# A change to a kernel

A Trainium2 kernel in Tile for eight cores. Each change is traced through the code before it is run; then its result is given, and at the end why.

## The inputs

From the reference program:

~~~python
kernel_name = 'mk_adj_resnorm_d4_adj_r2_f6f165'
~~~

The reference program's inputs, by name, type and shape, before any split over the cores:

~~~text
x: bfloat16 [4096, 128]
adj: bfloat16 [4096, 4096]
L0_gnn_W1: bfloat16 [128, 128]
L0_gnn_f1: bfloat16 [4096]
L0_gnn_W2: bfloat16 [128, 128]
L0_gnn_f2: bfloat16 [4096]
L1_gnn_beta: bfloat16 [1]
L2_gnn_W_msg: bfloat16 [128, 128]
L2_gnn_b_msg: bfloat16 [128]
L2_gnn_W_ih: bfloat16 [384, 128]
L2_gnn_W_hh: bfloat16 [384, 128]
L2_gnn_b_ih: bfloat16 [384]
L2_gnn_b_hh: bfloat16 [384]
L3_gnn_W_self: bfloat16 [128, 128]
L3_gnn_W_neigh: bfloat16 [128, 128]
~~~

## The kernel

This version passes the check below.

~~~python
import concourse.bass as bass
from concourse import mybir
from concourse.replica_groups import CoreAddress, get_dma_mask_from_physical, logical_to_physical_core_id
F32 = mybir.dt.float32
BF16 = mybir.dt.bfloat16
ALU = mybir.AluOpType
ACT = mybir.ActivationFunctionType
ENG = mybir.EngineType
ROWS = ("core_a", "core_b", "hbm")
GROUP = [list(range(8))]
EPS = 1e-5
EPS_N = 1e-7 * EPS / (128.0 + 1e-7)
CHUNKS = ((0, 1), (1, 1), (2, 2))
OUTS = ((0, 2), (2, 1), (3, 1))
def input_shard_spec():
    return {
        "adj": (ROWS, None),
        "L0_gnn_f1": (ROWS,),
        "L0_gnn_f2": (ROWS,),
    }
def kernel(tc, ins, outs):
    nc = tc.nc
    x, adj, out = ins["x"], ins["adj"], outs[0]
    V, S, T, G = nc.vector, nc.scalar, nc.tensor, nc.gpsimd
    with (
        tc.sbuf_pool(name="const", bufs=1) as const,
        tc.sbuf_pool(name="work", bufs=2) as work,
        tc.psum_pool(name="accp", bufs=1) as accp,
    ):
        ones = const.tile([128, 128], BF16, name="ones")
        V.memset(ones[:], 1.0)
        ident = const.tile([128, 128], BF16, name="ident")
        G.affine_select(out=ident[:], in_=ones[:], compare_op=ALU.is_equal, fill=0.0, base=0,
                        pattern=[[-1, 128]], channel_multiplier=1)
        epsc = const.tile([128, 1], F32, name="epsc")
        V.memset(epsc[:], EPS)
        mhalf = const.tile([128, 4], F32, name="mhalf")
        V.memset(mhalf[:], -0.5)
        adjn = const.tile([128, 8, 4, 512], BF16, name="adjn")
        xall = const.tile([128, 8, 4, 128], BF16, name="xall")
        adjv = adj[:, :].rearrange("(p t) (r c) -> p r t c", t=4, c=512)
        xv = x[:, :].rearrange("(r p t) d -> p r t d", p=128, t=4)
        w = {}
        def load_w(eng, *ks):
            for k in ks:
                w[k] = const.tile([128, 128], BF16, name=k)
                eng.dma_start(out=w[k][:], in_=ins[k][:, :])
        f1 = const.tile([128, 4], BF16, name="f1")
        def load_adj(r, a=0, b=4):
            nc.sync.dma_start(out=adjn[:, r, a:b, :], in_=adjv[:, r, a:b, :])
        def load_x(r):
            nc.sync.dma_start(out=xall[:, r, :, :], in_=xv[:, r, :, :])
        for r in range(8):
            if r == 6:
                nc.sync.dma_start(out=f1[:], in_=ins["L0_gnn_f1"][:].rearrange("(p t) -> p t", t=4))
                load_w(nc.sync, "L0_gnn_W1")
            if r == 7:
                load_x(7)
            load_adj(r, 0, 2)
            load_adj(r, 2, 4)
            if r < 7:
                load_x(r)
        load_w(nc.sync, "L0_gnn_W2")
        f2 = const.tile([128, 4], BF16, name="f2")
        nc.sync.dma_start(out=f2[:], in_=ins["L0_gnn_f2"][:].rearrange("(p t) -> p t", t=4))
        beta = const.tile([128, 1], BF16, name="beta")
        nc.sync.dma_start(out=beta[:], in_=ins["L1_gnn_beta"][:].unsqueeze(0).to_broadcast([128, 1]))
        for k in ("L2_gnn_W_ih", "L2_gnn_W_hh"):
            w[k] = const.tile([128, 3, 128], BF16, name=k)
            nc.sync.dma_start(out=w[k][:], in_=ins[k][:, :].rearrange("(g p) d -> p g d", p=128))
        load_w(nc.sync, "L2_gnn_W_msg", "L3_gnn_W_self", "L3_gnn_W_neigh")
        pid = nc.sync.partition_id()
        xloc = const.tile([128, 4, 128], BF16, name="xloc")
        nc.sync.dma_start(out=xloc[:], in_=x[bass.ds(pid * 512, 512), :].rearrange("(p t) d -> p t d", t=4))
        bmsg = const.tile([128, 1], BF16, name="bmsg")
        nc.sync.dma_start(out=bmsg[:], in_=ins["L2_gnn_b_msg"][:].rearrange("(p o) -> p o", o=1))
        bih = const.tile([128, 3], BF16, name="bih")
        nc.sync.dma_start(out=bih[:], in_=ins["L2_gnn_b_ih"][:].rearrange("(g p) -> p g", p=128))
        bhh = const.tile([128, 3], BF16, name="bhh")
        nc.sync.dma_start(out=bhh[:], in_=ins["L2_gnn_b_hh"][:].rearrange("(g p) -> p g", p=128))
        brow = const.tile([128, 384], BF16, name="brow")
        G.memset(brow[:], 0.0)
        nc.sync.dma_start(out=brow[0:1, :], in_=ins["L2_gnn_b_ih"][:].unsqueeze(0))
        nc.sync.dma_start(out=brow[1:2, :], in_=ins["L2_gnn_b_hh"][:].unsqueeze(0))
        AT = const.tile([128, 8, 4, 512], BF16, name="AT")
        ET = const.tile([128, 8, 4, 512], BF16, name="ET")
        sets = []
        for k in range(3):
            sets.append([const.tile([128, 8, n * 130], BF16, name="g%d_%d" % (k, c)) for c, (_, n) in enumerate(CHUNKS)])
        names = {"s1": 0, "xw2": 1, "s2": 0, "xn": 1, "x1": 2, "x2": 0, "x3": 1, "fin": 2}
        wid = {n: (130 if n in ("x1", "xw2") else 128) for n in names}
        chs = {n: (OUTS if n == "fin" else CHUNKS) for n in names}
        gfull = {n: [sets[s][c] for c in range(3)] for n, s in names.items()}
        gat = {n: [gfull[n][c][:, :, 0:chs[n][c][1] * wid[n]] for c in range(3)] for n in names if n != "fin"}
        mine = {n: [const.tile([128, chs[n][c][1], wid[n]], BF16, name="m_%s%d" % (n, c)) for c in range(3)] for n in names}
        for n in ("x2", "x3"):
            mine[n] = [mine[n][c][:] for c in range(2)] + [mine[n][2][:, k:k + 1, :] for k in range(2)]
            gat[n] = gat[n][:2] + [gfull[n][2][:, :, k * 128:(k + 1) * 128] for k in range(2)]
        gfull["fin"] = [sets[2][2], sets[0][2], sets[0][2]]
        gat["fin"] = [sets[2][2][:, :, 0:256], sets[0][2][:, :, 0:128], sets[0][2][:, :, 128:256]]
        fin_sems = [4 * list(names).index("fin") + c for c in range(3)]
        for c in range(3):
            V.memset(mine["x1"][c][:, :, 128:130], 1.0)
            V.memset(mine["xw2"][c][:, :, 128:130], 1.0)
        cc_cm = tc.collective(replica_groups=GROUP, shared_outs=[g[:] for s in sets for g in s], sems=4 * len(names))
        cc = cc_cm.__enter__()
        order = list(names)
        def gather(n, c):
            sem = cc.sems[order.index(n) * 4 + c]
            inc = cc.remote_dma_broadcast_einops(gat[n][c], mine[n][c][:, :, :].rearrange("p t d -> p (t d)"),
                                                 remote_sem=sem, repeat="R p f -> S p R f")
            cc.wait_inc(sem, inc, acquire=[gat[n][c]])
        def xj(n, c, r, tt):
            wd = wid[n]
            return gfull[n][c][:, r, tt * wd:(tt + 1) * wd]
        plan = []
        def at(t, fn, *a):
            plan.append((t, len(plan), fn, a))
        def chain(t, steps):
            for d, fn in steps:
                at(t, fn)
                t += d + 0.2
            return t
        def run():
            for t, _, fn, a in sorted(plan, key=lambda e: e[:2]):
                fn(*a)
        pools = {}
        def open_pool(key, **kw):
            cm = tc.psum_pool(name=key, **kw)
            pools[key] = (cm, cm.__enter__())
        def close_pool(key):
            pools.pop(key)[0].__exit__(None, None, None)
        def bank(shape, dt, name):
            return pools["pp"][1].tile(shape, dt, name=name, tag="pp")
        ms = tc.manual_schedule(engines={ENG.PE, ENG.DVE, ENG.Activation, ENG.Pool})
        ms.__enter__()
        open_pool("pp", bufs=4)
        wtmp = const.tile([128, 4], BF16, name="wtmp")
        S.activation(wtmp[:], ones[:, 0:4], ACT.Exp)
        pwarm = bank([128, 512], F32, "pwarm")
        for k in range(23):
            T.matmul(pwarm[:, 0:128], ones[:], ones[:], start=True, stop=True)
        acc1 = [accp.tile([128, n * 128], F32, name="a%d" % c, tag="a%d" % c) for c, (_, n) in enumerate(CHUNKS)]
        amx = const.tile([128, 4, 512], BF16, name="amx")
        def load_tr(r, h):
            if r == 7 and h == 1:
                for g in range(2):
                    pt = bank([128, 2, 256], BF16, "pt")
                    for t in range(2):
                        for q in range(2):
                            T.transpose(pt[:, q, t * 128:(t + 1) * 128], adjn[:, r, 2 * h + t, 2 * g + q:512:4], ident[:])
                    (V.tensor_copy if g else S.copy)(AT[:, r, 2 * g:2 * g + 2, 256:512], pt[:])
                return
            pt = bank([128, 4, 256], BF16, "pt")
            for t in range(2):
                for q in range(4):
                    T.transpose(pt[:, q, t * 128:(t + 1) * 128], adjn[:, r, 2 * h + t, q:512:4], ident[:])
            o = AT[:, r, :, h * 256:(h + 1) * 256]
            if h == 0:
                V.tensor_copy(o, pt[:])
            else:
                S.copy(o, pt[:])
        def load_max(r):
            if r == 1:
                V.tensor_tensor(amx[:], adjn[:, 0, :, :], adjn[:, 1, :, :], ALU.max)
            elif r > 1:
                V.tensor_tensor(amx[:], amx[:], adjn[:, r, :, :], ALU.max)
        def load_mm(r, gs):
            for g in gs:
                t0, nt = CHUNKS[g]
                for t in range(4):
                    T.matmul(acc1[g][:], xall[:, r, t, :], AT[:, r, t, t0 * 128:(t0 + nt) * 128],
                             start=(r == 0 and t == 0), stop=(r == 7 and t == 3))
        load_tr(0, 0)
        load_tr(0, 1)
        for r in range(1, 7):
            load_tr(r, 0)
            load_tr(r, 1)
            load_max(r)
            load_mm(r - 1, (0, 1, 2))
        load_tr(7, 0)
        load_max(7)
        load_mm(6, (0, 1))
        T1 = 20.0
        MM = 0.066
        def proj_chain(n, wt, c, accs, relu, scale):
            t0, nt = CHUNKS[c]
            h = {}
            def a():
                h["y"] = work.tile([128, nt * 128], BF16, name="yT%d" % c)
                if relu:
                    V.tensor_scalar(h["y"][:], accs[c][:], 0.0, None, ALU.max)
                elif c < 2:
                    S.copy(h["y"][:], accs[c][:])
                else:
                    V.tensor_copy(h["y"][:], accs[c][:])
            def b():
                h["p"] = bank([128, nt, 128], F32, "ps")
                for k in range(nt):
                    T.matmul(h["p"][:, k, :], h["y"][:, k * 128:(k + 1) * 128], wt[:], start=True, stop=True)
            def d():
                if scale is None:
                    V.tensor_copy(mine[n][c][:, :, 0:128], h["p"][:])
                else:
                    V.tensor_tensor(mine[n][c][:, :, 0:128], h["p"][:],
                                    scale[:, t0:t0 + nt].unsqueeze(2).to_broadcast([128, nt, 128]), ALU.mult)
                gather(n, c)
            return [(0.26, a), (0.1, b), (0.26, d)]
        at(T1, load_mm, 7, (0,))
        at(T1 + 0.26, load_mm, 7, (1,))
        at(T1 + 0.52, load_mm, 6, (2,))
        at(T1 + 1.04, load_tr, 7, 1)
        at(T1 + 2.1, load_mm, 7, (2,))
        for c, off in enumerate((0.45, 0.75, 2.8)):
            chain(T1 + off, proj_chain("s1", w["L0_gnn_W1"], c, acc1, False, f1))
        def stage(n, natural, T0, posts, width=128, seeded=None, gaps=(0, 0), planned=False, extra=(0,) * 4, fine=False):
            accs = []
            gs = [(t * 128, 128) for t in range(4)] if natural else [(t0 * 128, k * 128) for t0, k in CHUNKS]
            def mm(g, c, r, tt, st, sp):
                if not accs:
                    accs.extend(accp.tile([128, width if natural else wd_], F32, name="a%d" % q, tag="a%d" % q)
                                for q, (_, wd_) in enumerate(gs))
                if seeded and st:
                    seeded(g, accs)
                a = AT[:, r, CHUNKS[c][0] + tt, gs[g][0]:gs[g][0] + gs[g][1]]
                st = st and not seeded
                if natural:
                    T.matmul(accs[g][:], a, gfull[n][c][:, r, tt * wid[n]:tt * wid[n] + width], start=st, stop=sp)
                else:
                    T.matmul(accs[g][:], xj(n, c, r, tt), a, start=st, stop=sp)
            t = T0
            done = []
            parts = [(0, (0,)), (1, (0,))] + ([(2, (0,)), (2, (1,))] if fine else [(2, (0, 1))])
            for p, (c, tts) in enumerate(parts):
                if p:
                    t += gaps[p - 1]
                for g in range(len(gs)):
                    for tt in tts:
                        for r in range(8):
                            at(t, mm, g, c, r, tt, p == 0 and r == 0, p == len(parts) - 1 and tt == 1 and r == 7)
                            t += gs[g][1] / 128 * MM * ((1, 1.5, 1.9)[g] if fine and not natural and p == 3 else 1)
                    if p == len(parts) - 1:
                        t += extra[g]
                        done.append(t)
            for k, td in enumerate(done):
                (put if planned else chain)(td + (0.0 if planned else 0.2), posts(k, accs))
            return t
        def warm(t0, t1, every, pool, tag):
            h = {}
            def go():
                if not h:
                    h["t"] = pool().tile([128, 128], F32, name="wm", tag=tag)
                T.matmul(h["t"][:], ones[:], ones[:], start=True, stop=True)
            t = t0
            while t < t1:
                at(t, go)
                t += every
        am = const.tile([128, 4], BF16, name="am")
        amrow = const.tile([128, 512], BF16, name="amrow")
        bwrow = const.tile([128, 512], BF16, name="bwrow")
        bw = const.tile([128, 4], BF16, name="bw")
        hold = {}
        def spread(key, src, dst):
            def a():
                d = work.tile([128, 4, 128], BF16, name="dg")
                V.tensor_tensor(d[:], ident[:].unsqueeze(1).to_broadcast([128, 4, 128]),
                                src[:].unsqueeze(2).to_broadcast([128, 4, 128]), ALU.mult)
                hold[key] = d
            def b():
                hold[key, 1] = bank([128, 512], F32, "pr")
                T.matmul(hold[key, 1][:], ones[:], hold[key][:].rearrange("p t d -> p (t d)"), start=True, stop=True)
            def c():
                V.tensor_copy(dst[:], hold[key, 1][:])
            return [(0.4, a), (0.5, b), (0.4, c)]
        def rm1():
            V.tensor_tensor(amx[:, :, 0:256], amx[:, :, 0:256], amx[:, :, 256:512], ALU.max)
            V.tensor_tensor(amx[:, :, 0:128], amx[:, :, 0:128], amx[:, :, 128:256], ALU.max)
            V.tensor_reduce(am[:], amx[:, :, 0:128], mybir.AxisListType.X, ALU.max)
        f2f = const.tile([128, 4], F32, name="f2f")
        def bw1():
            V.tensor_copy(f2f[:], f2[:])
            c2 = work.tile([128, 4], F32, name="c2")
            V.tensor_scalar(c2[:], am[:], 1.0, 1e9, ALU.subtract, ALU.mult)
            V.tensor_tensor(c2[:], c2[:], c2[:], ALU.mult)
            b2 = work.tile([128, 3], F32, name="b2")
            V.tensor_copy(b2[:, 0:1], beta[:])
            V.tensor_scalar(b2[:, 1:2], beta[:], b2[:, 0:1], float(2.0 ** 50), ALU.mult, ALU.mult)
            V.tensor_scalar(b2[:, 2:3], beta[:], 1.0 / (128.0 + 1e-7), None, ALU.mult)
            V.tensor_scalar(bw[:], c2[:], b2[:, 1:2], b2[:, 2:3], ALU.is_lt, ALU.mult)
        difs = {}
        def f_dif(r, h, eng):
            d = work.tile([128, 2, 512], BF16, name="dif", bufs=4)
            eng.tensor_tensor(d[:], AT[:, r, 2 * h:2 * h + 2, :], amrow[:].unsqueeze(1).to_broadcast([128, 2, 512]), ALU.subtract)
            difs[r, h] = d
        def f_exp(r, h):
            S.activation(ET[:, r, 2 * h:2 * h + 2, :], difs[r, h][:], ACT.Exp, scale=1e9)
        todo = [(r, h) for h in range(2) for r in range(8)]
        def exps(t, k, eng=V):
            for q in range(k):
                if todo:
                    rh = todo.pop(0)
                    at(t, f_dif, *rh, eng)
                    t += 0.65 if eng is V else 1.9
                    at(t + 0.15, f_exp, *rh)
        wT = const.tile([128, 7, 128], BF16, name="wT")
        bmsgf = const.tile([128, 1], F32, name="bmsgf")
        bin_ = const.tile([128, 1], F32, name="bin_")
        bhn = const.tile([128, 1], F32, name="bhn")
        cen = const.tile([128, 128], BF16, name="cen")
        wsi = const.tile([128, 2, 128], BF16, name="wsi")
        w3h = const.tile([128, 384], BF16, name="w3h")
        w15 = const.tile([128, 384], BF16, name="w15")
        def gc1():
            pw = bank([128, 8, 128], BF16, "pw")
            T.transpose(pw[:, 0, :], w["L2_gnn_W_msg"][:], ident[:])
            for g in range(3):
                T.transpose(pw[:, 1 + g, :], w["L2_gnn_W_ih"][:, g, :], ident[:])
                T.transpose(pw[:, 4 + g, :], w["L2_gnn_W_hh"][:, g, :], ident[:])
            hold["pw"] = pw
        def gc1v():
            V.tensor_copy(wT[:], hold["pw"][:, 0:7, :])
            V.tensor_scalar(cen[:], ident[:], 1.0 / 128.0, None, ALU.subtract)
            V.tensor_copy(wsi[:, 0, :], w["L3_gnn_W_neigh"][:])
            V.tensor_tensor(wsi[:, 1, :], w["L3_gnn_W_self"][:], ident[:], ALU.add)
        def gc2():
            pc = bank([128, 3, 128], F32, "pc")
            T.matmul(pc[:, 0, :], cen[:], ident[:], start=True, stop=True)
            T.matmul(pc[:, 1, :], cen[:], wsi[:, 0, :], start=True, stop=True)
            T.matmul(pc[:, 2, :], cen[:], wsi[:, 1, :], start=True, stop=True)
            V.tensor_scalar(w3h[:], pc[:].rearrange("p a b -> p (a b)"), 0.5, None, ALU.mult)
            V.tensor_scalar(w15[:], pc[:].rearrange("p a b -> p (a b)"), 1.5, None, ALU.mult)
            V.tensor_copy(bmsgf[:], bmsg[:])
            V.tensor_copy(bin_[:], bih[:, 2:3])
            V.tensor_scalar(bhn[:], bhh[:, 2:3], 0.5, None, ALU.mult)
        rdeg = const.tile([128, 4], F32, name="rdeg")
        T2 = T1 + 3.5
        at(T1 + 3.2, gc1)
        at(T1 + 3.8, rm1)
        chain(T1 + 5.5, spread("am", am, amrow))
        exps(T2 + 3.9, 1, G)
        exps(T2 + 4.1, 2)
        T3 = stage("s1", False, T2, lambda c, accs: proj_chain("xw2", w["L0_gnn_W2"], c, accs, True, None))
        exps(T2 + 7.6, 1)
        def post3(t, accs):
            c = min(t, 2)
            def a():
                V.tensor_scalar(mine["s2"][c][:, t - CHUNKS[c][0], :], accs[t][:, 0:128], f2f[:, t:t + 1], None, ALU.mult)
                if t != 2:
                    gather("s2", c)
            def b():
                V.tensor_scalar(rdeg[:, t:t + 1], accs[t][:, 128:129], 1.0, None, ALU.max)
            return [(0.3, a), (0.1, b)]
        at(T3 + 1.2, bw1)
        exps(T3 + 1.6, 2, G)
        exps(T3 + 2.1, 2)
        at(T3 + 3.4, gc1v)
        at(T3 + 4.2, gc2)
        T4 = stage("xw2", True, T3, post3, width=129)
        for q in range(3):
            exps(T4 - 2.8 + 1.06 * q, 1)
        chain(T4 + 0.5, spread("bw", bw, bwrow))
        exps(T4 + 0.9, 1, G)
        at(T4 + 1.0, lambda: V.reciprocal(rdeg[:], rdeg[:]))
        exps(T4 + 2.0, 5)
        qT = const.tile([128, 512], BF16, name="qT")
        def bn(z, key):
            hold[key, "st"] = work.tile([128, 6], F32, name="st", bufs=6)
            V.bn_stats(hold[key, "st"][:], z)
        def aggr(key):
            hold[key] = work.tile([128, 2], F32, name="mv", bufs=8)
            V.bn_aggr(hold[key][:], hold[key, "st"][:])
        def add_eps(o, key, eps):
            V.tensor_scalar(o, hold[key][:, 1:2], float(eps), None, ALU.add)
        def pow_(key, k):
            hold[key, "rs"] = work.tile([128, k], F32, name="rs%d" % k, bufs=6)
            G.tensor_tensor(hold[key, "rs"][:], hold[key, "ve"][:], mhalf[:, 0:k], ALU.pow)
        def ve(key, k):
            hold[key, "ve"] = work.tile([128, k], F32, name="ve%d" % k, bufs=6)
        def norm(o, z, key, r):
            V.tensor_scalar(o, z, hold[key][:, 0:1], r, ALU.subtract, ALU.mult)
        def put(t, steps):
            for o, fn in steps:
                at(t + o, fn)
        def post4(t, accs):
            c = min(t, 2)
            k = t - CHUNKS[c][0]
            key = ("4", t)
            pair = ("4p", c)
            sl = slice(t * 128, (t + 1) * 128)
            h = {}
            def b():
                aggr(key)
                ve(key, 1)
                add_eps(hold[key, "ve"][:], key, EPS_N)
                if t != 3:
                    ve(pair, 1 if t < 2 else 2)
                add_eps(hold[pair, "ve"][:, max(t - 2, 0):max(t - 1, 1)], key, EPS)
            def d():
                h["xn"] = work.tile([128, 128], BF16, name="xn")
                norm(h["xn"][:], accs[t][:], key, hold[key, "rs"][:])
            def e():
                if t < 2:
                    h["pt"] = bank([128, 128], BF16, "ptq")
                else:
                    h["pt"] = accp.tile([128, 128], BF16, name="ptq%d" % t, tag="a%d" % (t - 2))
                T.transpose(h["pt"][:], h["xn"][:], ident[:])
            def f():
                (S.copy if t < 2 else V.tensor_copy)(mine["xn"][c][:, k, :], h["pt"][:])
                if t != 2:
                    gather("xn", c)
            def g():
                V.tensor_tensor(qT[:, sl], h["pt"][:], bwrow[:, sl], ALU.mult)
            def i():
                norm(mine["x1"][c][:, k, 0:128], accs[t][:], key, hold[pair, "rs"][:, max(t - 2, 0):max(t - 1, 1)])
                if t != 2:
                    gather("x1", c)
            o = 1.06 * (t - 3)
            steps = [(o + 0.2, lambda: bn(accs[t][:], key)), (o + 0.53, b), (o + 0.95, lambda: pow_(key, 1)), (o + 1.65, d),
                     (o + 2.12, e), (o + 2.4, f), (o + 2.45, g), ((-0.45, 1.3, 3.9, 4.2)[t], i)]
            if t != 2:
                steps.append(((-1.65, 0.45, 0, 2.95)[t], lambda: pow_(pair, 2 if t == 3 else 1)))
            return [(a - o, fn) for a, fn in steps]
        T5 = stage("s2", True, T4, post4, planned=True,
                   seeded=lambda g, accs: T.matmul(accs[g][:], ident[:], xloc[:, g, :], start=True, stop=False))
        att_cm = tc.sbuf_pool(name="att", bufs=3)
        def open_att():
            close_pool("pp")
            open_pool("sps", bufs=2, reuse_waits="tile")
            pools["att"] = (att_cm, att_cm.__enter__())
        oacc = []
        def open_o():
            oacc.extend(accp.tile([128, 129], F32, name="o%d" % t, tag="a%d" % t) for t in range(4))
        units = []
        for half in range(2):
            for c in range(2):
                for r in (0, 4):
                    units.append((half * 256, 2, [(c, r + q, 0) for q in range(4)]))
            if half == 0:
                for r in (0, 2, 4, 6):
                    units.append((0, 2, [(2, r + q // 2, q % 2) for q in range(4)]))
        for t in (2, 3):
            for r in (0, 4):
                units.append((t * 128, 1, [(2, r + q // 2, q % 2) for q in range(8)]))
        nu = len(units)
        Ps = {}
        def scores(k):
            i0, nt, bl = units[k]
            sp = pools["sps"][1].tile([128, len(bl), nt * 128], F32, name="sp", tag="sp")
            for q, (c, r, tt) in enumerate(bl):
                T.matmul(sp[:, q, :], xj("xn", c, r, tt), qT[:, i0:i0 + nt * 128], start=True, stop=True)
            e = pools["att"][1].tile([128, len(bl), nt * 128], BF16, name="e")
            S.activation(e[:], sp[:], ACT.Exp)
            Ps[k] = e
        def mask(k):
            i0, nt, bl = units[k]
            e = Ps[k]
            P = pools["att"][1].tile([128, len(bl), nt * 128], BF16, name="P")
            c, r, _ = bl[0]
            if c < 2:
                V.tensor_tensor(P[:], e[:], ET[:, r:r + 4, c, i0:i0 + nt * 128], ALU.mult)
            else:
                V.tensor_tensor(P[:].rearrange("p (a b) i -> p a b i", b=2), e[:].rearrange("p (a b) i -> p a b i", b=2),
                                ET[:, r:r + len(bl) // 2, 2:4, i0:i0 + nt * 128], ALU.mult)
            Ps[k] = P
        first = [True] * 4
        def pv_mm(k):
            i0, nt, bl = units[k]
            for t in range(i0 // 128, i0 // 128 + nt):
                lastu = max(q for q in range(nu) if units[q][0] <= t * 128 < units[q][0] + units[q][1] * 128)
                o = t * 128 - i0
                for q, (c, r, tt) in enumerate(bl):
                    T.matmul(oacc[t][:], Ps[k][:, q, o:o + 128], gfull["x1"][c][:, r, tt * 130:tt * 130 + 129],
                             start=first[t], stop=(k == lastu and q == len(bl) - 1))
                    first[t] = False
        TA = T5 + 1.0
        UN = 1.06
        tk = lambda k: TA + UN * k
        at(TA - 0.1, open_att)
        at(tk(2) + 0.35, open_o)
        for k in range(nu):
            at(tk(k), scores, k)
            at(tk(k) + (1.75 if k < nu - 1 else 1.45), mask, k)
            at(tk(k) + 2.52, pv_mm, k)
        T6 = tk(nu - 1) + 3.05
        x2T = const.tile([128, 512], BF16, name="x2T")
        def post5(T0, ts, slack=0.0):
            n = len(ts)
            key = ("5", ts[0])
            zs = {}
            def a(t):
                zs[t] = work.tile([128, 128], F32, name="z", bufs=4)
                zs[t, 1] = work.tile([128, 1], F32, name="rz", bufs=4)
                V.reciprocal(zs[t, 1][:], oacc[t][:, 128:129])
            def b(t):
                c = min(t, 2)
                V.scalar_tensor_tensor(zs[t][:], oacc[t][:, 0:128], zs[t, 1][:], mine["x1"][c][:, t - CHUNKS[c][0], 0:128], ALU.mult, ALU.add)
            def d(k):
                if k == 0:
                    ve(key, n)
                add_eps(hold[key, "ve"][:, k:k + 1], ("5", ts[k], 1), EPS)
            def e(k):
                t = ts[k]
                zs[t, 2] = work.tile([128, 128], BF16, name="x2n", bufs=3)
                norm(zs[t, 2][:], zs[t][:], ("5", t, 1), hold[key, "rs"][:, k:k + 1])
            def scratch(t, dt, name):
                if t < 2:
                    return accp.tile([128, 128], dt, name="%s%d" % (name, t), tag="a%d" % t)
                return bank([128, 128], dt, name)
            def f(t):
                zs[t, 3] = scratch(t, BF16, "pt")
                T.transpose(zs[t, 3][:], zs[t, 2][:], ident[:])
            def g(t):
                V.tensor_copy(x2T[:, t * 128:(t + 1) * 128], zs[t, 3][:])
            def i(t):
                zs[t, 4] = scratch(t, F32, "px")
                T.matmul(zs[t, 4][:], x2T[:, t * 128:(t + 1) * 128], wT[:, 0, :], start=True, stop=True)
            def j(t):
                V.tensor_copy(mine["x2"][t][:, 0, :], zs[t, 4][:])
                gather("x2", t)
            for k, t in enumerate(ts):
                at(T0 + 0.08 * k, a, t)
                at(T0 + 0.25 + 0.3 * k, b, t)
                at(T0 + 0.65 + 0.3 * k, lambda t: bn(zs[t][:], ("5", t, 1)), t)
                at(T0 + 1.0 + 0.3 * k, lambda t: aggr(("5", t, 1)), t)
                at(T0 + 1.2 + 0.3 * k, d, k)
                o = T0 + 2.3 + 0.3 * k + slack
                for q, (dt_, fn) in enumerate(((0, e), (0.45, f), (0.75, g), (1.1, i), (1.4, j))):
                    at(o + dt_, fn, k if q == 0 else t)
            at(T0 + 1.45 + 0.3 * (n - 1), pow_, key, n)
        post5(tk(7) + 3.2, (0, 1), 1.0)
        post5(tk(13) + 3.55, (2,))
        post5(tk(15) + 3.2, (3,))
        def close_att():
            close_pool("sps")
            open_pool("pp", bufs=4, reuse_waits="tile")
        at(T6, close_att)
        hn = const.tile([128, 512], BF16, name="hn")
        def prep6(t):
            sl = slice(t * 128, (t + 1) * 128)
            h = {}
            def a():
                h["ph"] = bank([128, 128], F32, "ph")
                T.matmul(h["ph"][:], wT[:, 6, :], x2T[:, sl], start=True, stop=True)
            def b():
                S.activation(hn[:, sl], h["ph"][:], ACT.Identity, scale=0.5, bias=bhn[:])
            return [(0, a), (0.3, b)]
        for t, o in enumerate((0.5, 0.8, 3.5, 5.5)):
            put(T6 + o, prep6(t))
        s3 = const.tile([128, 4, 128], F32, name="s3")
        def post6(c, accs):
            steps = []
            for k in range(CHUNKS[c][1]):
                steps += gru(CHUNKS[c][0] + k, accs, c, k, (0, 0.3, 0, 1.0)[CHUNKS[c][0] + k])
            return steps
        def gru(t, accs, c, k, lag):
            sl = slice(t * 128, (t + 1) * 128)
            h = {}
            def wt(key, dt):
                h[key] = work.tile([128, 128], dt, name=key, bufs=3)
                return h[key]
            def relu():
                S.activation(wt("msg", BF16)[:], accs[c][:, k * 128:(k + 1) * 128], ACT.Relu, bias=bmsgf[:])
            def pre():
                h["p"] = accp.tile([128, 3, 128], F32, name="gates%d" % t, tag="a%d" % (3, 0, 1, 2)[t])
                h["z3"] = bank([128, 384], F32, "z3")
                T.matmul(h["z3"][:], x2T[:, sl], w15[:], start=True, stop=False)
                for g in range(2):
                    T.matmul(h["p"][:, g, :], wT[:, 4 + g, :], x2T[:, sl], start=(g == 0), stop=False)
                    T.matmul(h["p"][:, g, :], brow[:, g * 128:(g + 1) * 128], ones[:], start=False, stop=False)
            def rz():
                for g in range(2):
                    T.matmul(h["p"][:, g, :], wT[:, 1 + g, :], h["msg"][:], start=False, stop=(g == 1))
            def trz():
                h["trz"] = work.tile([128, 2, 128], BF16, name="trz", bufs=3)
                S.activation(h["trz"][:], h["p"][:, 0:2, :], ACT.Tanh, scale=0.5)
            def v():
                V.tensor_tensor(wt("v", BF16)[:], h["trz"][:, 0, :], hn[:, sl], ALU.mult)
            def pv():
                T.matmul(h["p"][:, 2, :], wT[:, 3, :], h["msg"][:], start=True, stop=False)
                T.matmul(h["p"][:, 2, :], ident[:], hn[:, sl], start=False, stop=False)
                T.matmul(h["p"][:, 2, :], ident[:], h["v"][:], start=False, stop=True)
            def ozg():
                G.tensor_tensor(wt("u", BF16)[:], h["trz"][:, 1, :], x2T[:, sl], ALU.mult)
                G.tensor_scalar(wt("oz", BF16)[:], h["trz"][:, 1, :], -1.0, 1.0, ALU.mult, ALU.add)
            def nt():
                S.activation(wt("nT", BF16)[:], h["p"][:, 2, :], ACT.Tanh, bias=bin_[:])
            def z3g():
                T.matmul(h["z3"][:], h["u"][:], w3h[:], start=False, stop=False)
            def et():
                V.tensor_tensor(wt("eT", BF16)[:], h["oz"][:], h["nT"][:], ALU.mult)
            def z3e():
                T.matmul(h["z3"][:], h["eT"][:], w3h[:], start=False, stop=True)
            def var():
                bn(h["z3"][:, 0:128], ("6", t))
            def var2():
                aggr(("6", t))
                ve(("6", t), 1)
                add_eps(hold[("6", t), "ve"][:], ("6", t), EPS)
            def x3():
                V.tensor_scalar(mine["x3"][t][:, 0, :], h["z3"][:, 128:256], hold[("6", t), "rs"][:], None, ALU.mult)
                gather("x3", t)
            def st():
                S.activation(s3[:, t, :], h["z3"][:, 256:384], ACT.Copy, scale=hold[("6", t), "rs"][:])
            o = (0.2, 0.25, 0.9, 1.25, 1.65, 1.95, 1.7, 2.2, 2.35, 2.7, 2.95, 3.4, 3.75, 4.2, 4.8, 5.0)
            fns = (relu, pre, rz, trz, v, pv, ozg, nt, z3g, et, z3e, var, var2, lambda: pow_(("6", t), 1), x3, st)
            return [(a + (lag if q else 0), fn) for q, (a, fn) in enumerate(zip(o, fns))]
        T7 = stage("x2", False, T6, post6, gaps=(0, 0, 0.3), planned=True, fine=True)
        outv = out[:, :].rearrange("(r p t) d -> p r t d", p=128, t=4)
        def post7(t, accs):
            c = max(t - 1, 0)
            key = ("7", t)
            h = {}
            def a():
                h["z"] = work.tile([128, 128], F32, name="z", bufs=4)
                V.scalar_tensor_tensor(h["z"][:], accs[t][:], rdeg[:, t:t + 1], s3[:, t, :], ALU.mult, ALU.add)
            def d():
                h["sd"] = work.tile([128, 1], F32, name="sd", bufs=4)
                S.activation(h["sd"][:], hold[key][:, 1:2], ACT.Sqrt, bias=epsc[:])
            def e():
                V.reciprocal(h["sd"][:], h["sd"][:])
            def f():
                norm(mine["fin"][c][:, t - OUTS[c][0], :], h["z"][:], key, h["sd"][:])
            return [(0.2, a), (0.6, lambda: bn(h["z"][:], key)), (0.95, lambda: aggr(key)), (1.2, d), (1.6, e), (1.8, f)]
        at(T7 + 7.5, lambda: S.activation(wtmp[:], ones[:, 0:4], ACT.Sqrt))
        warm(T7 + 0.1, T7 + 3.6, 0.13, lambda: accp, "a3")
        stage("x3", True, T7 + 3.6, post7, gaps=(0, 0), planned=True)
        print('PLAN', T2, T3, T4, T5, TA, T6, T7)
        run()
        for arm in tc.SwitchCoreId([ENG.Pool], n=512):
            rank = arm.logical % 8
            phys = [logical_to_physical_core_id(arm.logical - rank + r, arm.node_id_4) for r in range(8)]
            masks = [get_dma_mask_from_physical(p, phys[0]) for p in phys]
            first = CoreAddress.from_physical(phys[0])
            for c in range(3):
                sem = cc.sems[fin_sems[c]]
                cc.remote_dma(gat["fin"][c][:, rank, :], mine["fin"][c][:, :, :].rearrange("p t d -> p (t d)"), remote_sem=sem,
                              pid=first.pnc, routing_id=first.rid, dma_engine_mask=masks[rank])
                if rank == 0:
                    cc.wait_inc(sem, sum(m.bit_count() for m in masks), acquire=[gat["fin"][c]])
        for c in range(2):
            nc.sync.dma_start(out=outv[:, :, 2 * c:2 * c + 2, :],
                              in_=gfull["fin"][c][:, :, 0:256].rearrange("p r (t d) -> p r t d", d=128))
        ms.__exit__(None, None, None)
        pools["att"][0].__exit__(None, None, None)
        cc_cm.__exit__(None, None, None)
        close_pool("pp")
~~~

## The check

Each version is built for the chip and then run in the instruction-level simulator with its race detector on. The run must end, and the outputs must be finite and agree with the reference within bounds. A version can fail by a data race, a semaphore race, a deadlock, NaN or inf, wrong values, a read of memory that it has not written, or a refusal by the build. The simulator fills memory that was never written with NaN and refuses most reads of bytes that still belong to an earlier tile. Tile gives a tile its slot at its first write; tiles of one tag take their slots in the order in which the code first writes them, while other ready work may be reordered; a deadlock over slots is found when the kernel is built. The race detector takes semaphore waits and drains, with what follows from them, as order. Queue order serves between TensorE's matmuls and transposes, except in the row-tile case below; on another engine it does not order a compute instruction's write after an earlier compute instruction's read, whatever the distance. It also counts as data races, when nothing orders them, two engines on one PSUM bank and 32-partition quadrant, reads included; two matmuls from different row tiles of one tiling mode into one bank and quadrant; and two Pool instructions in which different Q7 cores both read or both write the same 16 partitions, the cores being counted from each operand's start partition. A wait on an engine's compute instruction covers its earlier compute instructions. Most reads of SBUF or PSUM bytes last written under another tensor's name are refused, padding included.

## Change 1, to the kernel above

~~~diff
--- before.py
+++ after.py
@@ -124,6 +124,19 @@
         def run():
             for t, _, fn, a in sorted(plan, key=lambda e: e[:2]):
                 fn(*a)
+        def greedy(t0, ops):
+            end, free, left = {}, {}, dict(ops)
+            while left:
+                cand = []
+                for n, (prio, eng, dur, deps, fn) in left.items():
+                    if all(d in end for d in deps):
+                        s = max([free.get(eng, t0), t0] + [end[d] + (0.13 if ops[d][1] == eng else 0.2) * (eng != "PE" or ops[d][1] != eng) for d in deps])
+                        cand.append((s, prio, n))
+                s, _, n = min(cand)
+                _, eng, dur, _, fn = left.pop(n)
+                at(s, fn)
+                end[n] = free[eng] = s + dur
+            return end
         pools = {}
         def open_pool(key, **kw):
             cm = tc.psum_pool(name=key, **kw)
@@ -213,7 +226,7 @@
         at(T1 + 2.1, load_mm, 7, (2,))
         for c, off in enumerate((0.45, 0.75, 2.8)):
             chain(T1 + off, proj_chain("s1", w["L0_gnn_W1"], c, acc1, False, f1))
-        def stage(n, natural, T0, posts, width=128, seeded=None, gaps=(0, 0), planned=False, extra=(0,) * 4, fine=False):
+        def stage(n, natural, T0, posts, width=128, seeded=None, gaps=(0, 0), planned=False, extra=(0,) * 4, fine=False, tail=None):
             accs = []
             gs = [(t * 128, 128) for t in range(4)] if natural else [(t0 * 128, k * 128) for t0, k in CHUNKS]
             def mm(g, c, r, tt, st, sp):
@@ -234,11 +247,13 @@
             for p, (c, tts) in enumerate(parts):
                 if p:
                     t += gaps[p - 1]
+                if tail and p == 3:
+                    return tail(t, lambda g, r: mm(g, 2, r, 1, False, r == 7), accs)
                 for g in range(len(gs)):
                     for tt in tts:
                         for r in range(8):
                             at(t, mm, g, c, r, tt, p == 0 and r == 0, p == len(parts) - 1 and tt == 1 and r == 7)
-                            t += gs[g][1] / 128 * MM * ((1, 1.5, 1.9)[g] if fine and not natural and p == 3 else 1)
+                            t += gs[g][1] / 128 * MM
                     if p == len(parts) - 1:
                         t += extra[g]
                         done.append(t)
@@ -547,12 +562,17 @@
         for t, o in enumerate((0.5, 0.8, 3.5, 5.5)):
             put(T6 + o, prep6(t))
         s3 = const.tile([128, 4, 128], F32, name="s3")
-        def post6(c, accs):
-            steps = []
-            for k in range(CHUNKS[c][1]):
-                steps += gru(CHUNKS[c][0] + k, accs, c, k, (0, 0.3, 0, 1.0)[CHUNKS[c][0] + k])
-            return steps
-        def gru(t, accs, c, k, lag):
+        def tail6(T0, mm, accs):
+            ops = {}
+            for g, d in enumerate((MM, MM, 2 * MM)):
+                for r in range(0, 8, 2):
+                    ops["mm", g, r] = ((-1, 0.5, 2.5)[g], "PE", 2 * d, [("mm", g, r - 2)] if r else [], lambda g=g, r=r: (mm(g, r), mm(g, r + 1)))
+            for t in range(4):
+                c = min(t, 2)
+                for n, (eng, d, deps, fn) in gru(t, accs, c, t - c).items():
+                    ops[n, t] = (t, eng, d, [k if isinstance(k, tuple) else (k, t) for k in deps], fn)
+            return greedy(T0, ops)
+        def gru(t, accs, c, k):
             sl = slice(t * 128, (t + 1) * 128)
             h = {}
             def wt(key, dt):
@@ -601,10 +621,26 @@
                 gather("x3", t)
             def st():
                 S.activation(s3[:, t, :], h["z3"][:, 256:384], ACT.Copy, scale=hold[("6", t), "rs"][:])
-            o = (0.2, 0.25, 0.9, 1.25, 1.65, 1.95, 1.7, 2.2, 2.35, 2.7, 2.95, 3.4, 3.75, 4.2, 4.8, 5.0)
-            fns = (relu, pre, rz, trz, v, pv, ozg, nt, z3g, et, z3e, var, var2, lambda: pow_(("6", t), 1), x3, st)
-            return [(a + (lag if q else 0), fn) for q, (a, fn) in enumerate(zip(o, fns))]
-        T7 = stage("x2", False, T6, post6, gaps=(0, 0, 0.3), planned=True, fine=True)
+            return {
+                "relu": ("ACT", 0.25, [("mm", c, 6)], relu),
+                "pre": ("PE", 0.46, ([("relu", t - 1)] if t else []) + ([("relu", 3)] if t == 3 else []), pre),
+                "rz": ("PE", 0.13, ["relu", "pre"], rz),
+                "trz": ("ACT", 0.27, ["rz"], trz),
+                "v": ("DVE", 0.13, ["trz"], v),
+                "ozg": ("POOL", 0.64, ["trz"], ozg),
+                "pv": ("PE", 0.2, ["v", "trz"], pv),
+                "nt": ("ACT", 0.25, ["pv"], nt),
+                "z3g": ("PE", 0.2, ["ozg"], z3g),
+                "et": ("DVE", 0.13, ["ozg", "nt"], et),
+                "z3e": ("PE", 0.2, ["et", "z3g"], z3e),
+                "var": ("DVE", 0.2, ["z3e"], var),
+                "var2": ("DVE", 0.4, ["var"], var2),
+                "pow": ("POOL", 0.5, ["var2"], lambda: pow_(("6", t), 1)),
+                "x3": ("DVE", 0.26, ["pow"], x3),
+                "st": ("ACT", 0.25, ["x3"], st),
+            }
+        E6 = stage("x2", False, T6, None, gaps=(0, 0, 0.3), fine=True, tail=tail6)
+        T7 = E6["x3", 0] + 1.4
         outv = out[:, :].rearrange("(r p t) d -> p r t d", p=128, t=4)
         def post7(t, accs):
             c = max(t - 1, 0)
@@ -621,10 +657,10 @@
             def f():
                 norm(mine["fin"][c][:, t - OUTS[c][0], :], h["z"][:], key, h["sd"][:])
             return [(0.2, a), (0.6, lambda: bn(h["z"][:], key)), (0.95, lambda: aggr(key)), (1.2, d), (1.6, e), (1.8, f)]
-        at(T7 + 7.5, lambda: S.activation(wtmp[:], ones[:, 0:4], ACT.Sqrt))
-        warm(T7 + 0.1, T7 + 3.6, 0.13, lambda: accp, "a3")
-        stage("x3", True, T7 + 3.6, post7, gaps=(0, 0), planned=True)
-        print('PLAN', T2, T3, T4, T5, TA, T6, T7)
+        at(E6["st", 3] + 0.1, lambda: S.activation(wtmp[:], ones[:, 0:4], ACT.Sqrt))
+        warm(E6["pre", 3] + 0.05, T7, 0.13, lambda: accp, "a3")
+        stage("x3", True, T7, post7, gaps=(0, 0), planned=True)
+        print('PLAN', T6, T7, {k: round(v-E6['mm',0,6],2) for k,v in E6.items()})
         run()
         for arm in tc.SwitchCoreId([ENG.Pool], n=512):
             rank = arm.logical % 8
~~~

### Trace

1. The hunks in order.
 - `greedy(t0, ops)` is new: a Python list scheduler that calls `at(s, fn)` and returns end times. It touches no memory.
 - `stage(...)` gains `tail`. At part index 3 it returns `tail(t, lambda g, r: mm(g, 2, r, 1, False, r == 7), accs)`. The 1.5 and 1.9 time factors go.
 - `post6` becomes `tail6`: 12 pairs of x2 matmuls into a0, a1 and a2, plus the ops of four `gru` calls.
 - `gru` returns a dict of engine, duration, deps and function. The function bodies (gates in a3, a0, a1, a2; `z3` in `pp`) are untouched.
 - `T7 = E6["x3", 0] + 1.4`. The x3 stage starts at T7, the warm matmuls on a3 start after `pre` 3, and the Sqrt warm follows `st` 3.

2. Does the Python run? Gru entries are `(eng, d, deps, fn)` and are rebuilt as `(t, eng, d, deps, fn)`, which `greedy` unpacks as five. String deps become `(k, t)`, and tuples such as `("mm", c, 6)` and `("relu", t - 1)` are existing keys. `min(cand)` compares tuple names with strings first, so ties never compare unlike types. Every dep has a producer and no cycle exists, so `cand` is never empty. `posts=None` is never called, because part 3 returns before the loop over `done`. The late-bound names are safe: `lambda g=g, r=r` binds early, and `t` in the `pow_` lambda is an argument of `gru`.

3. Are all x2 products still accumulated? Parts 0, 1 and 2 emit c=0, c=1 and (2, tt 0), with start only at p=0, r=0. The tail emits tt=1 for r = 0,1 then 2,3, 4,5, 6,7, chained by deps, with stop at r=7. That is 32 matmuls per group, the same set as before. The other stages have three parts at most, so p never reaches 3 there.

4. When does the tail begin? One tt costs 4·8·0.066 = 2.112, so the tail's t0 is T6 + 6.336 + 0.3 = T6 + 6.636. The last x2 gather, `j` for t=3, is at tk(15)+3.2+2.3+1.4 = T6 + 3.85. The last `prep6` step is at T6 + 5.8. Both precede the tail, so x2 chunk 3, `x2T` and `hn` are written before they are read in code order.

5. Greedy by hand, relative to t0 (start times).
 - mm(0,·) at 0 to 0.528, `pre`0 0.528, `relu`0 0.728, mm(1,0) 0.988, mm(1,2) 1.12, `rz`0 1.252, mm(1,4) 1.382, mm(1,6) 1.514, `trz`0 1.582.
 - `pre`1 1.646, `relu`1 1.852, `v`0 and `ozg`0 2.052, mm(2,0) 2.106, `rz`1 2.37, `pv`0 2.5, `pre`2 and `trz`1 2.7, `nt`0 2.97.
 - `z3g`0 3.16, mm(2,2) 3.36, `pv`1 3.624, `z3e`0 3.824, `nt`1 4.024, mm(2,4) 4.224, mm(2,6) 4.488, `z3e`1 4.804.
 - `relu`2 4.952, `relu`3 5.202, `rz`2 5.402, `pre`3 5.652 (end 6.112), `x3`0 5.934 (end 6.194), `rz`3 6.112, `pv`2 about 6.53, `trz`3 about 6.64, `x3`1 about 6.83, `nt`2 about 6.93.
 - `pv`3 about 7.44, `z3g`2 7.64, `nt`3 and `z3e`2 about 7.84, `z3g`3 8.11, `z3e`3 8.77, `pow`2 9.17, `x3`2 9.90, `pow`3 10.10, `x3`3 10.80, `st`3 11.26 (end 11.51).
 T7 is 7.594.

6. Could the a0 to a2 slots be retaken too soon? `pre`1 takes a0 and depends on `relu`0, the only reader of accs[0]. `pre`2 takes a1 after `relu`1. `pre`3 takes a2, and both halves of accs[2] are read by `relu`2 and `relu`3, both listed as deps of `pre` 3. `pre`0 takes a3, left by oacc[3], which was last read near T6 + 0.4. Each previous reader is emitted first.

7. Could the warm tile on a3 block PE? It starts at 6.162. The gates of t=0 on a3 are last written by `pv`0 at 2.5 and last read by `nt`0 at 2.97. Both are emitted earlier and neither depends on anything behind the warm matmuls. The last warm comes before 7.594.

8. Now the x3 stage starts while units 2 and 3 are unfinished, so does its accumulator claim collide? Each group takes 0.528 in part 0.
 - g0 writes a0 at 7.594; gates 1 end with `nt`1 at 4.02.
 - g1 writes a1 at 8.12; gates 2 end with `nt`2 at 6.93.
 - g2 writes a2 at 8.65; gates 3 end with `nt`3 at 7.84.
 - g3 writes a3 at 9.18; the warm tile is finished.
 The tightest is a2, and its last reader is still emitted first. `nt`3 needs `pv`3 at 7.44, ahead of the stage on the PE queue.

9. Does any x3 matmul come before its gather? Part 0 is at 7.594 against gather 0 at 5.934. Part 1 is at 9.706 against gather 1 at 6.83. Part 2 is at 11.818 against gathers 2 at 9.90 and 3 at 10.80. All precede their reads, the last by about one unit.

10. Can a wait on x3 chunk 0 stall PE for ever? Matmuls from 7.594 wait for all cores' chunk 0, and `z3e`2, `z3g`3 and `z3e`3 queue behind them. Chunk 0 needs only ops before 6.2 on each core, so the wait is met. Part 1 needs chunk 1, which needs `z3e`1 at 4.8. Chunks 2 and 3 need `z3e`2 and `z3e`3, both emitted before part 1 at 9.706. No cycle forms, even if the receive wait sits on the Pool queue.

11. The `pp` slots: the four `z3` tiles fill bufs=4 in order 0 to 3. Earlier occupants (`ph`, `pt`, `px`) are consumed before the tail, and no later `bank` call follows. `work` tags with bufs=3: `msg` 3 at 5.20 follows `pv`0; `trz` 3 follows `v`0 and `ozg`0; `eT` 3 follows `z3e`0; `nT` 3 follows `et`0. `rs1` with six slots holds four here.

12. PSUM flags: `pre` starts gate 0 with first_mm and gate 1 without; `pv` uses start=True in the same bank. The Trainium skill's PSUM page says first_mm clears bits over the bank and leaves data. `pv` depends on `v` and `trz`, hence on the finished `rz`, so no open sum is lost. The `z3` start sits in `pre`, before `z3g` and `z3e`. `z3e` lists `z3g` and `et`, so its stop is last.

13. Remote overwrite: x3 lands in set 1 where xn was. A core sends x3 chunk 0 only after mm(0,6), which needs x2 chunk 3 from every core, sent after that core's last attention unit and so after its xn reads. Fin 1 and 2 land in x2's chunk 2; fin needs every x3 chunk, and a core's chunk 2 follows its mm(2,6). No semaphore index changes.

14. Tail of x3: `post7` for t=0 reads `s3` at about 11.818+1.056+0.2 = 13.07, after `st`3 at 11.26. The Sqrt warm at 11.61 follows every Tanh and `st`. All operands keep their old engines and shapes.

15. Weighing: no fault was met. The riskiest new access is the early x3 claim of a2 at 8.65 together with part 2's read of chunk 3 at 11.818. They close on `nt`3 at 7.84 and gather 3 at 10.80, both earlier in code order. The forecast is a pass.

Verdict before the run: it passes the check (chance of passing: 88 in 100).

### Result

The version passed the check.

## Why change 1 passed

A near version deadlocked:

~~~text
concourse.bass_interp.DeadlockException: Deadlock detected!
Tile msg_1647 (needed by I-1648, InstActivation from kernel.py::582) is waiting for a slot of tag 'msg' (without tag= or offset=, a tile's tag is its name) of pool 'work' (bufs=3); all of that tag's slots are held by msg_1622, msg_1630, msg_1645.
If the tiles on a line above must be live at the same time, raise bufs= for their tag or give some of them another tag.
Core 0, ins I-1659, InstActivation from kernel.py::595 deadlocked waiting for instruction I-1648, InstActivation from kernel.py::582 to start in instruction I-1659
[cut]
~~~

From that version to this one:

~~~diff
--- before.py
+++ after.py
@@ -567,5 +567,5 @@
             for g, d in enumerate((MM, MM, 2 * MM)):
                 for r in range(0, 8, 2):
-                    ops["mm", g, r] = (g - 4, "PE", 2 * d, [("mm", g, r - 2)] if r else [], lambda g=g, r=r: (mm(g, r), mm(g, r + 1)))
+                    ops["mm", g, r] = ((-1, 0.5, 2.5)[g], "PE", 2 * d, [("mm", g, r - 2)] if r else [], lambda g=g, r=r: (mm(g, r), mm(g, r + 1)))
             for t in range(4):
                 c = min(t, 2)
@@ -661,5 +661,5 @@
         warm(E6["pre", 3] + 0.05, T7, 0.13, lambda: accp, "a3")
         stage("x3", True, T7, post7, gaps=(0, 0), planned=True)
-        print('PLAN', T6, T7, E6)
+        print('PLAN', T6, T7, {k: round(v-E6['mm',0,6],2) for k,v in E6.items()})
         run()
         for arm in tc.SwitchCoreId([ENG.Pool], n=512):
~~~

The easiest place to break is the order on ACT of the four `relu` ops against `trz` of tile 0. `wt` gives tag `msg` `bufs=3`, and four tiles are written. Tile 3's `msg` must wait until tile 0's last reader, `pv`, is done. `pv` lists `v` and `trz`.

`greedy` orders by earliest start, then priority, so the `mm` priorities decide. With `((-1, 0.5, 2.5)[g], "PE", 2 * d,` the x2 pairs of g=2 yield to the gru work of tiles 0, 1 and 2. Relative to the tail's start, `trz` 0 falls at 1.582, `pv` 0 at 2.5 and `relu` 3 at 5.202. The slot's release is issued first.

The near version's `g - 4` puts every `mm` pair ahead of `pre` 0. By hand PE then stays on x2 until 2.112, `relu` 3 starts at 2.562 and `trz` 0 only at 2.902. The message fits: `msg_1647` waits with three `msg` tiles held, and I-1659, an activation, waits for I-1648 to start. Counting down from the diff's hunk at line 567, kernel.py::582 is the `S.activation` of `relu` and kernel.py::595 that of `trz`. A fourth `msg` tile makes I-1648 `relu` 3, and by the times above I-1659 is `trz` 0. The ring closes: `relu` 3 waits for `pv` 0 to free a slot, `pv` 0 needs `trz` 0, and `trz` 0 stands behind `relu` 3 on ACT. The rule, a tag's slots and the engine's code order, comes from the message and the kernel. The `greedy` dependencies hold no slot edge for `msg`; only the resulting times protect it.

On a chip. No chip run of this version is shown, and a pass in the simulator leaves that open.

The trace in hindsight. The forecast was right. Steps 5 and 11 decided it: "msg 3 at 5.20 follows pv0" is the order the near version lost, though step 15 ranked other accesses as riskiest.

Step 15's "part 2's read of chunk 3 at 11.818" is false: tt=0 of g=0 runs first, so gather 3 is first read at 11.818 + 0.528 = 12.346. Step 9's "the last by about one unit" shares this: 12.346 − 10.804 is about 1.54.

Step 10 omits `z3g` 2 (7.644) from the ops behind the first x3 matmuls; its argument still holds. Its open remark on a Pool receive wait is moot, since a default `cc.wait_inc` executes nothing.

The pass settles the slot and race doubts for this simulated schedule.

To carry over. When a list scheduler replaces fixed offsets, and its dependencies name data but not slots, compute the order of the write that reuses a tag's first slot against the last reader of that slot, on every engine in between.
